# A change to a kernel

A Trainium2 kernel in raw Bass. Each change is traced through the code before it is run; then its result is given, and at the end why.

## The inputs

From the reference program:

~~~python
kernel_name = 'mk_vit_tower_d2_tok_img1024_r4_b74220'
~~~

The reference program's inputs, by name, type and shape:

~~~text
x: float32 [16, 3, 96, 96]
L0_tok_W1: float32 [768, 256]
L0_tok_b1: float32 [256]
L0_tok_W2: float32 [256, 256]
L0_tok_b2: float32 [256]
L0_attn_qkv_w: float32 [256, 768]
L0_attn_qkv_b: float32 [768]
L0_attn_out_w: float32 [256, 256]
L0_attn_out_b: float32 [256]
L0_attn_w1: float32 [256, 1024]
L0_attn_b1: float32 [1024]
L0_attn_w2: float32 [1024, 256]
L0_attn_b2: float32 [256]
L0_attn_g1: float32 [256]
L0_attn_be1: float32 [256]
L0_attn_g2: float32 [256]
L0_attn_be2: float32 [256]
L0_ffn_shared_up: float32 [2, 128, 256]
L0_ffn_shared_down: float32 [2, 256, 128]
L0_ffn_routed_up: float32 [16, 128, 256]
L0_ffn_routed_down: float32 [16, 256, 128]
L0_ffn_router_w: float32 [16, 256]
L1_attn_Wq: float32 [256, 256]
L1_attn_bq: float32 [256]
L1_attn_Wk: float32 [256, 256]
L1_attn_bk: float32 [256]
L1_attn_Wv: float32 [256, 256]
L1_attn_bv: float32 [256]
L1_attn_Wo: float32 [256, 256]
L1_attn_bo: float32 [256]
L1_ffn_in_proj_w: float32 [4, 768, 256]
L1_ffn_in_proj_b: float32 [4, 768]
L1_ffn_out_proj_w: float32 [4, 256, 256]
L1_ffn_out_proj_b: float32 [4, 256]
L1_ffn_ln1_w: float32 [4, 256]
L1_ffn_ln1_b: float32 [4, 256]
L1_ffn_lin1_w: float32 [4, 1024, 256]
L1_ffn_lin1_b: float32 [4, 1024]
L1_ffn_lin2_w: float32 [4, 256, 1024]
L1_ffn_lin2_b: float32 [4, 256]
L1_ffn_ln2_w: float32 [4, 256]
L1_ffn_ln2_b: float32 [4, 256]
L1_ffn_gate_w: float32 [4, 256]
L1_ffn_gate_b: float32 [4]
~~~

## The kernel

This version passes the check below. Parts that the changes do not touch are left out, as marked.

~~~python
from collections import Counter
from contextlib import ExitStack
import numpy as np
import concourse.bass as bass
from concourse import mybir
F32 = mybir.dt.float32
F32R = mybir.dt.float32r
ALU = mybir.AluOpType
ACT = mybir.ActivationFunctionType
AX = mybir.AxisListType
P = 128
D = 256
C = D // P
IMAGES = 16
TOK = 36
HALVES = 2
HI = IMAGES // HALVES
NT = HI * TOK
HD = 16
HC = P // HD
PATCH = 768
KP = PATCH // P
FF = 1024
ROUTED, SHARED, TOPK = 16, 2, 4
EXPERTS, TOP2 = 4, 2
LN_EPS = 1e-5
ATTN_EPS = 1e-6
GROUPS = [(0, 3), (3, 3), (6, 2)]
SLOTS = 3
PITCH = SLOTS * TOK
MARGIN = (SLOTS - 1) * TOK
PADDED = MARGIN + HI * PITCH
TILE = 512
RING = 5
STAGES = 2
RT = 96
RB = NT // RT
UB = 4
WB = 4
HID = 8
def bias_columns():
    names = [("tok_b1", 2), ("tok_b2", 2), ("l0_qk_b", 4), ("l0_out_b", 2), ("l0_b1", 8), ("l0_b2", 2),
             ("g1", 2), ("be1", 2), ("g2", 2), ("be2", 2), ("l1_out_b", 2)]
    for e in range(EXPERTS):
        names += [(f"e{e}_qk_b", 4), (f"e{e}_out_b", 2), (f"e{e}_b1", 8), (f"e{e}_b2", 2),
                  (f"e{e}_g1", 2), (f"e{e}_be1", 2), (f"e{e}_g2", 2), (f"e{e}_be2", 2)]
    at, out = 0, {}
    for name, n in names:
        out[name] = (at, n)
        at += n
    return out, at
TOK_TILES = (PATCH + D) * D // (P * TILE)
ATT_ALONE = 4 * D * D // (P * TILE)
BLOCK_TILES = ATT_ALONE + 2 * D * FF // (P * TILE)
MOE_TILES = SHARED + ROUTED
ATT_TILES = [TOK_TILES] + [TOK_TILES + BLOCK_TILES + MOE_TILES + ATT_ALONE + e * BLOCK_TILES for e in range(EXPERTS)]
K_MEAN = 0
K_BLOCK = K_MEAN + P
K_DELTA = K_BLOCK + PITCH
K_IDENT = K_DELTA + TOK
K_FIRST = K_IDENT + P
K_EYE8 = K_FIRST + RB * ROUTED
K_ONES = K_EYE8 + HI
K_SHAPE = K_ONES + P
def shape_constants():
    k = np.zeros((P, K_SHAPE), np.float32)
    k[:, K_MEAN:K_MEAN + P] = 1.0 / D
    r = np.arange(PITCH)
    k[:PITCH, K_BLOCK:K_BLOCK + PITCH] = r[:, None] // TOK == r[None] // TOK
    k[:PITCH, K_DELTA:K_DELTA + TOK] = r[:, None] % TOK == np.arange(TOK)[None]
    k[:, K_IDENT:K_IDENT + P] = np.eye(P)
    k[:, K_FIRST:K_FIRST + RB * ROUTED] = np.arange(RB * ROUTED) % ROUTED != 0
    k[:HI, K_EYE8:K_EYE8 + HI] = np.eye(HI)
    k[:, K_ONES:K_ONES + P] = 1.0
    return k
def build_tower(nc, patches, weights, biases, vbias, hbias, router, gate, gate_b, constants, out, mixed):
    bcol, nbias = bias_columns()
    tiles = weights.shape[1] // TILE
    with ExitStack() as ctx:
        def sb(name, shape, dt=F32):
            return ctx.enter_context(nc.sbuf_tensor(name, shape, dt))
        def sem(name):
            return ctx.enter_context(nc.semaphore(name))
        u_ring = [ctx.enter_context(nc.psum_tensor(f"u_ring{i}", [P, TILE], F32)) for i in range(UB)]
        w_ring = [ctx.enter_context(nc.psum_tensor(f"w_ring{i}", [P, TILE], F32)) for i in range(WB)]
# ... lines 86 to 100 left out
        t1 = sb("t1", [P, HALVES, C, NT])
# ... lines 102 to 122 left out
        sel_n = sb("sel_n", [RT, 4])
        sel_c = sb("sel_c", [RT, RB * ROUTED])
        top = sb("top", [RT, RB, 8])
        xm = sb("xm", [P, HALVES, C, HI])
        lg1 = sb("lg1", [HI, HALVES, 8])
        gl = sb("gl", [HI, HALVES, EXPERTS])
        ge = sb("ge", [HI, HALVES, EXPERTS])
        top1 = sb("top1", [HI, HALVES, 8])
        wx = sb("wx", [HI, HALVES, EXPERTS, HI])
        wimg = sb("wimg", [P, HALVES, EXPERTS, HI])
        with nc.sbuf_tensor("gb", [P, 2, NT], F32) as gb, \
                nc.sbuf_tensor("gth", [ROUTED, HALVES, NT], F32R) as gth, \
                nc.sbuf_tensor("gtl", [ROUTED, HALVES, NT], F32R) as gtl:
            pass
        qks = sb("qks", [P, C, 3, NT], F32R)
        with nc.sbuf_tensor("patch_raw", [P, HALVES, KP, NT], F32) as patch_raw, \
                nc.sbuf_tensor("patch_h", [P, HALVES, KP, NT], F32R) as patch_h, \
                nc.sbuf_tensor("patch_l", [P, HALVES, KP, NT], F32R) as patch_l:
            pass
        with nc.sbuf_tensor("head_products", [PITCH, 2, HD ** 3], F32) as head_products:
            pass
        qkx = sb("qkx", [P, HC, C, 3, NT], F32R)
        with nc.sbuf_tensor("av", [P, C, HC, NT], F32) as av:
            pass
        hid = sb("hid", [P, HID, 2, NT], F32R)
        k_dma = sem("k_dma")
        patch_dma = [sem(f"patch_dma{hv}") for hv in range(HALVES)]
        stage_dma = [sem(f"stage_dma{i}") for i in range(STAGES)]
        aid_dma = [sem(f"aid_dma{i}") for i in range(STAGES)]
        w_high = sem("w_high")
        w_ready = sem("w_ready")
        w_used = sem("w_used")
        k_ready = sem("k_ready")
        zeroed = sem("zeroed")
        patch_split = sem("patch_split")
        u_full, u_taken = sem("u_full"), sem("u_taken")
        d_full, d_taken = sem("d_full"), sem("d_taken")
        a_split = sem("a_split")
        norm_in = sem("norm_in")
        squared = sem("squared")
        act_out = sem("act_out")
        dve_in = sem("dve_in")
        dve_step = sem("dve_step")
        qk_split = sem("qk_split")
        pads_ready = sem("pads_ready")
        hb_dma = sem("hb_dma")
        ho_ready = sem("ho_ready")
        h_soft = sem("h_soft")
        h_mixed = sem("h_mixed")
        mixed_dma = sem("mixed_dma")
        back_dma = [sem(f"back_dma{i}") for i in range(2)]
        vb_dma = sem("vb_dma")
        qk_dma = [sem(f"qk_dma{c}") for c in range(C)]
        v_split = sem("v_split")
        v_dma = [sem(f"v_dma{c}") for c in range(C)]
        mx_ready = sem("mx_ready")
        r_ready = sem("r_ready")
        ps_ready = sem("ps_ready")
        av_dma = [[sem(f"av_dma{hv}_{c}") for c in range(C)] for hv in range(HALVES)]
        hid_ready = sem("hid_ready")
        hid_used = sem("hid_used")
        gate_ready = sem("gate_ready")
        xm_ready = sem("xm_ready")
        wx_ready = sem("wx_ready")
        out_ready = sem("out_ready")
        out_dma = sem("out_dma")
        flat = "p h c n -> p (h c n)"
        hb = xr[:].rearrange(flat)[:, 0:3 * D]
        hq = t2[0:PITCH].rearrange(flat)[:, 0:4 * D]
        hp = av[0:PITCH].rearrange("p c s n -> p (c s n)")[:, 0:HD ** 3]
        hv_p = head_products
        units = [(hv, g) for hv in range(HALVES) for g in range(len(GROUPS))]
        cube = [HD, HD, HD]
        SHARE = 6
        def value_products(u, heads):
            m, na = GROUPS[units[u][1]][1] * TOK, heads.stop - heads.start
            val = hq[0:m, D * (2 + u % 2):D * (3 + u % 2)].rearrange("p (b d) -> p d b", d=HD)
            shape = [m, na, HD, HD]
            return (hv_p[0:m, u % 2].rearrange("p (a d b) -> p a d b", a=HD, b=HD)[:, heads],
                    (h_s(u).rearrange("p (a b) -> p a b", b=HD)[:, heads].unsqueeze(2).to_broadcast(shape),
                     val.unsqueeze(1).to_broadcast(shape)))
        def h_s(u):
            return e_t[0:GROUPS[units[u][1]][1] * TOK, u % 2, 0:D]
        block = ctx.enter_context(nc.Block())
        def bc(name, i):
            return bias[:, bcol[name][0] + i:bcol[name][0] + i + 1]
        class Tally:
            def __init__(self, eng):
                self.eng, self.n = eng, Counter()
            def up(self, s, by=1):
                self.n[s.name] += by
                return s, by
            def more(self, s, by=1):
                self.n[s.name] += by
                self.eng.wait_ge(s, self.n[s.name])
            def own(self, s):
                self.eng.wait_ge(s, self.n[s.name])
            def room(self, s, used, size):
                if used >= size:
                    self.eng.wait_ge(s, used - size + 1)
        steps = [(hv, c, g) for hv in range(HALVES) for c in range(C) for g in range(len(GROUPS))]
        J, G = len(steps), len(GROUPS)
        ROUNDS = range(-2, J + 1)
        STAGE = {G - 3 + G * c: c for c in range(C)}
        PREPARE = {G - 2 + G * c: c for c in range(C)}
        N2_VAR = -1
        GATE_LOGITS = -2
        OUT_P = 2 * J // 3 + 1
        N1_VAR = OUT_P + 2
        FF_TILES = [("up", 0), ("up", 1), ("down", 0), ("up", 2), ("down", 1), ("down", 2), ("up", 3), ("down", 3)]
        LEAD, BETWEEN = 5, 3
        FF_REST = ([(1, i) for i in range(LEAD)]
                   + [(hv, i) for i in range(LEAD, len(FF_TILES)) for hv in range(HALVES)])
        FF_ORDER = [(0, i) for i in range(LEAD)] + FF_REST
        LATE = 2 * sum(way == "up" for way, _ in FF_TILES[BETWEEN:LEAD])
        made = [(hv, FF_TILES[i][1]) for hv, i in FF_ORDER if FF_TILES[i][0] == "up"]
        eaten = [(hv, FF_TILES[i][1]) for hv, i in FF_ORDER if FF_TILES[i][0] == "down"]
        aided = {blk: [i for i in range(ATT_TILES[blk] + ATT_ALONE + RING, ATT_TILES[blk] + BLOCK_TILES + RING - 1)
                       if i < tiles] for blk in range(1 + EXPERTS)}
        MOE_AHEAD, moe_tile = RING - 2, ATT_TILES[0] + BLOCK_TILES
        moe_aided = {e: moe_tile + e + MOE_AHEAD for e in range(1, MOE_TILES)}
        all_aided = list(range(STAGES)) + [i for blk in aided for i in aided[blk]] + list(moe_aided.values())
        EARLY = range(2, 1 + EXPERTS)
        def u_rounds(softmax, before, base):
            u, out = base + 2 * C + HALVES * before, {}
            for j in ROUNDS:
                if 0 <= j + 1 < J:
                    u += 1
                    out["scores", steps[j + 1][:2]] = u
                u += softmax and 0 <= j < J
                if 0 <= j - 1 < J:
                    hv, c, g = steps[j - 1]
                    u += GROUPS[g][1]
                    out[hv, c] = u
                u += 2 * (j in STAGE) + HALVES * (before and j == N2_VAR) + (j == N1_VAR)
            return out, u + 2
        norm_u, ff_u = HALVES, HALVES * FF // P
        av_full = []
        banks_u = HALVES * C + 2 * norm_u
        for blk in range(1 + EXPERTS):
            products_at, banks_u = u_rounds(blk > 0, blk > 1, banks_u)
            av_full.append(products_at)
            banks_u += ff_u
            if blk == 0:
                banks_u += norm_u + HALVES * (SHARED + 2 * ROUTED) + 2 * norm_u
        @block.gpsimd
        def _(pool):
            def load(i):
                pool.dma_start(stage[:, i % STAGES], weights[:, TILE * i:TILE * (i + 1)]
                               ).then_inc(stage_dma[i % STAGES], 16)
            t = Tally(pool)
            def expand_v(c):
                for s in range(SLOTS):
                    r = slice(TOK * s, TOK * (s + 1))
                    g = sum(ni > s for _, ni in GROUPS)
                    to, come = (ap[:, 0:g].bitcast(F32).rearrange("p g (l d) -> p (g l) d", l=2)[:, :, P * c:P * (c + 1)]
                                for ap in (vm[r, s], vs[r]))
                    pool.dma_start(to, come).then_inc(v_dma[c], 16)
            first_tile = {}
            for blk in range(1 + EXPERTS):
                first_tile[ATT_TILES[blk] + RING] = (blk, 0)
                first_tile[ATT_TILES[blk] + RING + C + 1] = (blk, 1)
            for z in (qpad, kpad):
                nc.gpsimd.memset(z[:].bitcast(F32), 0.0).then_inc(zeroed, 1)
            for i in range(tiles):
                if i == ATT_TILES[0] + 3:
                    pool.wait_ge(u_full, HALVES * C)
                    nc.gpsimd.memset(qkx[:].bitcast(F32), 0.0).then_inc(zeroed, 1)
                if i == ATT_TILES[1] - ATT_ALONE + RING:
                    for u, (hv, g) in enumerate(units):
                        m = GROUPS[g][1] * TOK
                        pool.wait_ge(h_soft, u + 1)
                        mine = HD if u < len(units) - 1 else SHARE
                        p4, args = value_products(u, slice(0, mine))
                        nc.gpsimd.tensor_tensor(p4, *args, ALU.mult).then_inc(h_mixed, 1)
                        if mine == HD:
                            pool.wait_ge(h_mixed, 2 * u + 1)
                            nc.gpsimd.tensor_tensor(p4[..., 0:HD // 2], p4[..., 0:HD // 2], p4[..., HD // 2:],
                                                    ALU.add).then_inc(h_mixed, 1)
                    pool.wait_ge(ho_ready, len(units))
                    nc.gpsimd.memset(qkx[:].bitcast(F32).rearrange("p s c i n -> p (s c i n)")[:, 0:2 * HD ** 3], 0.0
                                     ).then_inc(zeroed, 1)
                if i in first_tile:
                    blk, part = first_tile[i]
                    if part == 0:
                        t.more(v_split)
                        for c in range(C):
                            expand_v(c)
                        t.more(v_split)
                        pool.wait_ge(u_taken, av_full[blk][0, 0])
                        expand_v(0)
                    else:
                        pool.wait_ge(u_taken, av_full[blk][0, 1])
                        expand_v(1)
                raw = stage[:, i % STAGES]
                if i in all_aided:
                    t.more(w_high)
                else:
                    t.more(stage_dma[i % STAGES], 16)
                    if i >= RING:
                        pool.wait_ge(w_used, i - RING + 1)
                    nc.gpsimd.tensor_copy(wh[:, i % RING], raw).then_inc(w_ready, 1)
                    pool.wait_ge(w_ready, 2 * i + 1)
                nc.gpsimd.tensor_tensor(wl[:, i % RING], raw, wh[:, i % RING].bitcast(F32),
                                        ALU.subtract).then_inc(w_ready, 1 + (i in all_aided))
                if i + STAGES < tiles and i + STAGES not in all_aided:
                    pool.wait_ge(w_ready, 2 * (i + 1))
                    load(i + STAGES)
        @block.sync
        def _(sp):
            t = Tally(sp)
            for i in range(STAGES):
                sp.dma_start(stage[:, i], weights[:, TILE * i:TILE * (i + 1)]).then_inc(aid_dma[i], 16)
            sp.dma_start(patch_raw[:, 0], patches[0]).then_inc(patch_dma[0], 16)
            for dst, src in ((kshape, constants), (bias, biases), (rt_raw, router), (gt, gate)):
                sp.dma_start(dst[:], src).then_inc(k_dma, 16)
            sp.dma_start(gtb[:], gate_b.partition_broadcast(P)).then_inc(k_dma, 16)
            sp.dma_start(patch_raw[:, 1], patches[1]).then_inc(patch_dma[1], 16)
            sp.dma_start(vb[:, 0], vbias[0].partition_broadcast(P)).then_inc(vb_dma, 16)
            for n in range(1 + EXPERTS):
# ... lines 343 to 357 left out
                def extract(blk, hv, c):
                    sp.wait_ge(u_taken, av_full[blk][hv, c])
                    for s in range(HC):
                        r = slice(HD * s, HD * (s + 1))
                        sp.dma_start(t1[r, hv, c], av[r, c, s]).then_inc(av_dma[hv][c], 16)
                if n == 1:
                    sp.wait_ge(zeroed, 4)
                def expand(c, scored=None):
                    t.more(qk_split)
                    if scored:
                        sp.wait_ge(u_taken, scored)
                    for s in range(HC):
                        r = slice(HD * s, HD * (s + 1))
                        sp.dma_start(qkx[r, s, c].bitcast(F32), qks[r, c].bitcast(F32)).then_inc(qk_dma[c], 16)
# ... lines 372 to 382 left out
                for i in aided[n] + (list(moe_aided.values()) if n == 0 else []):
                    if n + 1 in EARLY and i == aided[n][-1]:
                        expand(0)
                    sp.wait_ge(w_ready, 2 * (i - STAGES + 1))
# ... lines 387 to 393 left out
        def _(pe):
            t = Tally(pe)
            n = Counter()
            def u_bank():
                t.room(u_taken, n["u"], UB)
                n["u"] += 1
                return u_ring[(n["u"] - 1) % UB]
            def d_bank():
                t.room(d_taken, n["d"], WB)
                n["d"] += 1
                return w_ring[(n["d"] - 1) % WB]
            def product(o, lhs, rhs, start, stop):
                first = nc.tensor.matmul(o, lhs[0], rhs[0], start=start, stop=False)
                second = nc.tensor.matmul(o, lhs[0], rhs[1], start=False, stop=False)
                if n["tiles_done"]:
                    first.then_inc(w_used, n["tiles_done"])
                    n["tiles_done"] = 0
                if n["hid_done"]:
                    second.then_inc(hid_used, n["hid_done"])
                    n["hid_done"] = 0
                return nc.tensor.matmul(o, lhs[1], rhs[0], start=False, stop=stop)
            def tile(i):
                pe.wait_ge(w_ready, 2 * (n["tile"] + i + 1))
                return (n["tile"] + i) % RING
            def done(k):
                n["tile"] += k
                n["tiles_done"] += k
            def w(s, col, width=P):
                return wh[:, s, col:col + width], wl[:, s, col:col + width]
            def a(hv, k, cols=slice(0, NT)):
                return ah[:, hv, k, cols], al[:, hv, k, cols]
            def feature_mean(o, src, full):
                for k in range(C):
                    last = nc.tensor.matmul(o[:, 0:NT], kshape[:, K_MEAN:K_MEAN + P], src[:, k],
                                            start=(k == 0), stop=(k == C - 1))
                last.then_inc(full, 1)
            def mean(src, hv, added=None):
                if added:
                    pe.wait_ge(d_taken, added)
                else:
                    t.more(norm_in)
                feature_mean(d_bank(), src[:, hv], d_full)
            def variance(hv):
                t.more(squared)
                feature_mean(u_bank(), t2[:, hv], u_full)
            def norms(src, residual):
                ends = [n["d"] - C * (HALVES - 1 - hv) if residual else None for hv in range(HALVES)]
                for hv in range(HALVES):
                    mean(src, hv, ends[hv])
                for hv in range(HALVES):
                    variance(hv)
            def linear2(hv, s, bank, full):
                for m in range(2):
                    o = bank()[:, 0:NT]
                    for k in range(C):
                        last = product(o, w(s, P * (2 * m + k)), a(hv, k), k == 0, k == C - 1)
                    last.then_inc(full, 1)
                return last
            def prepare(hv, c, with_v=True, with_qk=True, ahead=0):
                if with_qk:
                    if c == 0:
                        t.more(a_split)
                    for i in range(2):
# ... lines 457 to 459 left out
                        last.then_inc(u_full, 1)
                if c == 0 and with_v:
                    s = tile(2)
                    for i0, ni in GROUPS:
# ... lines 464 to 468 left out
            def image_logits():
                t.more(xm_ready)
                for hv in range(HALVES):
                    o = d_bank()[0:HI, 0:EXPERTS]
                    for k in range(C):
                        last = nc.tensor.matmul(o, xm[:, hv, k], gt[:, EXPERTS * k:EXPERTS * (k + 1)],
                                                start=(k == 0), stop=(k == C - 1))
                    last.then_inc(d_full, 1)
            def spread_gates():
                t.more(wx_ready)
                for hv in range(HALVES):
                    nc.tensor.matmul(d_bank()[:, 0:EXPERTS * HI], kshape[0:HI, K_ONES:K_ONES + P],
                                     wx[:, hv].rearrange("i e j -> i (e j)"), start=True, stop=True).then_inc(d_full, 1)
            def attention(blk):
                softmax, before = blk > 0, blk > 1
                first, xr_before = n["tile"], n["d"]
                scores = {}
                def out_proj(hv):
                    t.more(a_split)
                    n["tile"] = first + 3
                    linear2(hv, tile(0), d_bank, d_full)
                    n["tile"] = first
                    return n["d"]
                def images(step):
                    hv, c, g = step
                    i0, ni = GROUPS[g]
                    for i in range(ni):
                        at = PITCH * (i0 + i) + MARGIN - TOK * i
                        yield (slice(at, at + ni * TOK), slice(TOK * (i0 + i), TOK * (i0 + i + 1)),
                               i == 0, i == ni - 1)
# ... lines 499 to 507 left out
                for j in ROUNDS:
                    if j + 2 < J:
                        hv, c, g = steps[j + 2]
                        r = slice(0, GROUPS[g][1] * TOK)
                        if g == 0 and softmax:
                            t.more(pads_ready)
                            t.more(qk_dma[c], 16 * HC)
                        if softmax:
                            o = d_bank()[r, 0:HC * TOK]
                            for padded, own, start, stop in images(steps[j + 2]):
                                last = nc.tensor.matmul(o, qpad[:, c, padded], qkx[:, :, c, 2, own], start=start, stop=stop)
                            last.then_inc(d_full, 1)
                    if 0 <= j + 1 < J:
                        hv, c, g = steps[j + 1]
                        r = slice(0, GROUPS[g][1] * TOK)
                        if g == 0 and not softmax:
                            t.more(pads_ready)
                            t.more(qk_dma[c], 16 * HC)
                        o = u_bank()[r, 0:HC * TOK]
                        for padded, own, start, stop in images(steps[j + 1]):
                            last = product(o, (kpad[:, 0, c, padded], kpad[:, 1, c, padded]),
                                           (qkx[:, :, c, 0, own], qkx[:, :, c, 1, own]), start, stop and not softmax)
                        if softmax:
                            t.more(mx_ready)
                            last = nc.tensor.matmul(o, block_w[r, r], mx[r, (j + 1) % 2], start=False, stop=True)
                        last.then_inc(u_full, 1)
                        scores[j + 1] = n["u"]
                    if 0 <= j < J:
                        r = slice(0, GROUPS[steps[j][2]][1] * TOK)
                        pe.wait_ge(u_taken, scores[j])
                        o = (u_bank() if softmax else d_bank())[r, 0:HC * TOK]
                        nc.tensor.matmul(o, kshape[r, K_BLOCK:K_BLOCK + r.stop], e_t[r, j % 2], start=True, stop=True
                                         ).then_inc(u_full if softmax else d_full, 1)
                    if 0 <= j - 1 < J:
                        hv, c, g = steps[j - 1]
# ... lines 543 to 547 left out
                        for i in range(ni):
                            o = u_bank()[:, 0:HC * TOK]
                            product(o, (vm[r, i, g, P * c:P * (c + 1)], vm[r, i, g, D + P * c:D + P * (c + 1)]),
                                    (eh[r, (j - 1) % 3], el[r, (j - 1) % 3]), True, True
                                    ).then_inc(u_full, 1)
                    if j in STAGE:
                        prepare(1, STAGE[j], with_v=False)
                    if j in PREPARE:
                        prepare(1, PREPARE[j], with_qk=False)
                        if PREPARE[j] == C - 1:
                            n["tiles_done"] += 3
                    if before and j == N2_VAR:
                        for hv in range(HALVES):
                            variance(hv)
                    if blk == 1 and j == GATE_LOGITS:
                        image_logits()
                    if blk == 1 and j == GATE_LOGITS + 2:
                        spread_gates()
                    if j == OUT_P:
# ... lines 567 to 591 left out
                for hv, i in FF_REST:
                    if (hv, i) == (0, len(FF_TILES) - 1) and blk + 1 in EARLY:
                        prepare(0, 0, with_v=False, ahead=len(FF_TILES))
                    ff(hv, i)
                end()
            def feed_forward():
                acc, before = {}, t.n[hid_ready.name]
                slots = {pair: 2 * k for k, pair in enumerate(made)}
                def fold(hv):
                    acc[hv] = [d_bank() for _ in range(C)]
                def tile_products(hv, i):
# ... lines 603 to 606 left out
                    else:
                        for b in range(2):
                            block = slots[hv, p] + b
                            pe.wait_ge(hid_ready, before + block + 1)
                            for m in range(C):
                                last = product(acc[hv][m][:, 0:NT], w(s, P * (2 * b + m)),
                                               (hid[:, block % HID, 0], hid[:, block % HID, 1]),
                                               p == 0 and b == 0, p == len(FF_TILES) // 2 - 1 and b == 1)
                                if p == len(FF_TILES) // 2 - 1 and b == 1:
                                    last.then_inc(d_full, 1)
                            n["hid_done"] += 1
                    if hv == HALVES - 1:
                        n["tiles_done"] += 1
                def end():
                    n["tile"] += len(FF_TILES)
                    n["hid"] += 2 * len(made)
                    t.up(hid_ready, 2 * len(made))
                return tile_products, fold, end
            def back(u):
                if u >= 0:
                    m = GROUPS[units[u][1]][1] * TOK
                    t.more(back_dma[u % 2], 16)
                    for c in range(C):
                        nc.tensor.transpose(d_bank()[:, 0:m], rs[0:m, u % 2, P * c:P * (c + 1)],
                                            kshape[0:m, K_IDENT:K_IDENT + m]).then_inc(d_full, 1)
# ... lines 632 to 671 left out
            E = SHARED + ROUTED
            for e in range(E + 1):
                if e < E:
                    s = tile(1 if e else 0)
                    for hv in range(HALVES):
# ... lines 677 to 680 left out
                        if e >= SHARED:
                            if e == SHARED and hv == 0:
                                pe.wait_ge(d_taken, gates)
                            r = e - SHARED
# ... lines 685 to 727 left out
        def _(act):
            t = Tally(act)
            n = Counter()
            def bank():
                t.more(u_full)
                n["u"] += 1
                return u_ring[(n["u"] - 1) % UB]
            def rsqrt(hv):
                o = bank()[:, 0:NT]
                nc.scalar.activation(rstd[:, hv], o, ACT.Ln, bias=eps_t[:, 0:1]).then_inc(*t.up(u_taken))
                t.own(u_taken)
                nc.scalar.activation(rstd[:, hv], rstd[:, hv], ACT.Exp, scale=-0.5).then_inc(*t.up(r_ready))
            def squares(hv, mean_taken=d_taken, _one=1):
                t.more(dve_in)
                for c, s in enumerate((mean_taken, squared)):
                    nc.scalar.activation(t2[:, hv, c], t1[:, hv, c], ACT.Square).then_inc(s, 1)
            def affine(hv, g, b):
                t.more(dve_in)
                for c in range(C):
                    last = nc.scalar.activation(ah[:, hv, c], t2[:, hv, c], ACT.Identity,
                                                scale=bc(g, c), bias=bc(b, c))
                last.then_inc(*t.up(act_out))
            def norms(g=None, b=None):
                for hv in range(HALVES):
                    squares(hv)
                for hv in range(HALVES):
                    rsqrt(hv)
                if g:
                    for hv in range(HALVES):
                        affine(hv, g, b)
            def round_tile(i):
                t.more(aid_dma[i % STAGES], 16)
                if i >= RING:
                    act.wait_ge(w_used, i - RING + 1)
                nc.scalar.activation(wh[:, i % RING], stage[:, i % STAGES], ACT.Copy).then_inc(w_high, 1)
            def attention(blk, qk_bias, norm1, before, f, b1):
                softmax = blk > 0
                def prepare(hv, c, qk_bias=qk_bias):
                    for i, dst in ((0, t1), (1, t2)):
                        o = bank()[:, 0:NT]
                        nc.scalar.activation(dst[:, hv, c], o, ACT.Identity, bias=bc(qk_bias, 2 * i + c)
                                             ).then_inc(*t.up(u_taken))
                    if not softmax:
                        for _m in range(2):
                            t.more(dve_in)
                            nc.scalar.activation(xr[:, hv, c], xr[:, hv, c], ACT.Exp).then_inc(*t.up(act_out))
# ... lines 774 to 783 left out
                for j in ROUNDS:
                    if j == N1_VAR:
                        squares(0)
                    if 0 <= j + 1 < J:
# ... lines 788 to 790 left out
                        n["e"] += 1
                        score_f, sc = (ACT.Exp, HD ** -0.5) if softmax else (ACT.Identity, 1.0)
                        nc.scalar.activation(e_t[r, (j + 1) % 2], o, score_f, scale=sc).then_inc(*t.up(u_taken))
                    if softmax and 0 <= j < J:
                        r = slice(0, GROUPS[steps[j][2]][1] * TOK)
                        o = bank()[r, 0:HC * TOK]
# ... lines 797 to 800 left out
                    if 0 <= j - 1 < J:
# ... lines 802 to 807 left out
                        for i in range(ni):
                            o = bank()[:, 0:HC * TOK].rearrange("p (s q) -> p s q", q=TOK)
                            at = TOK * (i0 + i)
                            nc.scalar.activation(av[:, c, :, at:at + TOK], o, ACT.Copy
                                                 ).then_inc(*t.up(u_taken))
                    if blk == 1 and j == GATE_LOGITS + 1:
                        for hv in range(HALVES):
                            t.more(dve_in)
                            nc.scalar.activation(ge[:, hv], gl[:, hv], ACT.Exp).then_inc(*t.up(act_out))
                    if j in STAGE:
                        prepare(1, STAGE[j])
                    if before and j == N2_VAR:
                        for hv in range(HALVES):
                            rsqrt(hv)
# ... lines 822 to 825 left out
                def hiddens(k):
                    for _ in range(k):
                        hidden(f, todo.pop(0))
# ... lines 829 to 832 left out
                hiddens(LATE)
                if not softmax:
                    nc.scalar.preload_act_table_set("natural_log_exp_and_others")
                rsqrt(1)
# ... lines 837 to 847 left out
            def hidden(f, b):
                o = bank()[:, 0:NT]
                t.room(hid_ready, n["hf"], 2)
                nc.scalar.activation(hf[:, n["hf"] % 2], o, f, **({"bias": b} if b is not None else {})
                                     ).then_inc(*t.up(u_taken))
                n["hf"] += 1
# ... lines 854 to 888 left out
        def _(dve):
# ... lines 890 to 892 left out
            def step(ins):
                ins.then_inc(*t.up(dve_step))
                t.own(dve_step)
            def tell(ins, s):
                ins.then_inc(*t.up(s))
                t.own(s)
            def banks(k=1):
                n["u"] += k
            def taken():
                n["u"] += 1
                dve.wait_ge(u_taken, n["u"])
            def bank():
                t.more(d_full)
                n["d"] += 1
                return w_ring[(n["d"] - 1) % WB]
            def take(ins):
                ins.then_inc(*t.up(d_taken))
                t.own(d_taken)
            def split(src, hv):
                step(v.tensor_copy(ah[:, hv], src))
                tell(v.tensor_tensor(al[:, hv], src, ah[:, hv].bitcast(F32), ALU.subtract), a_split)
            def affine(dst, hv, g, b):
                for c in range(C):
                    step(v.tensor_scalar(dst[:, hv, c], t2[:, hv, c], bc(g, c), bc(b, c), ALU.mult, ALU.add))
            def low(src, hv, g, b):
                affine(src, hv, g, b)
                t.more(act_out)
                tell(v.tensor_tensor(al[:, hv], src[:, hv], ah[:, hv].bitcast(F32), ALU.subtract), a_split)
            def center(src, hv, from_u=False):
                if from_u:
                    n["u"] += 1
                    dve.wait_ge(u_full, n["u"])
                    o = u_ring[(n["u"] - 1) % UB][:, 0:NT]
                else:
                    o = bank()[:, 0:NT]
                    t.up(d_taken)
                tell(v.tensor_tensor(t1[:, hv], src[:, hv], o.unsqueeze(1).to_broadcast([P, C, NT]), ALU.subtract),
                     dve_in)
            def normal(dst, hv, s=None):
                t.more(r_ready)
                ins = v.tensor_tensor(dst[:, hv], t1[:, hv], rstd[:, hv].unsqueeze(1).to_broadcast([P, C, NT]), ALU.mult)
                if s is not None:
                    tell(ins, s)
                else:
                    step(ins)
            def norms(src, dst, g=None, b=None, last=False, then=None):
                for hv in range(HALVES):
                    center(src, hv)
                banks(HALVES)
                for hv in range(HALVES):
                    normal(t2 if g else dst, hv, then if last or not g else dve_in)
                if g:
                    for hv in range(HALVES):
                        (affine if last else low)(dst, hv, g, b)
            def residual(dst, src, b, halves=range(HALVES)):
                for hv in halves:
                    for c in range(C):
                        o = bank()[:, 0:NT]
                        if b:
                            take(v.scalar_tensor_tensor(dst[:, hv, c], o, bc(b, c), src[:, hv, c], ALU.add, ALU.add))
                        else:
                            take(v.tensor_tensor(dst[:, hv, c], o, src[:, hv, c], ALU.add))
            def gated(e, hv):
                for c in range(C):
                    step(v.tensor_tensor(by_image(rstd[:])[:, c], by_image(xr[:, hv])[:, c],
                                         wimg[:, hv, e].unsqueeze(2).to_broadcast([P, HI, TOK]), ALU.mult))
                last = v.tensor_tensor(h[:, hv], h[:, hv], rstd[:], ALU.add)
                if e == EXPERTS - 1:
                    tell(last, out_ready)
                else:
                    step(last)
            def images(ap):
                return ap[:, :, MARGIN:PADDED].rearrange("p c (i w) -> p c i w", w=PITCH)[:, :, :, 0:TOK]
            def by_image(ap):
                return ap.rearrange("p c (i q) -> p c i q", q=TOK)
            def image_gates(stage):
                for hv in range(HALVES):
                    if stage == 0:
                        step(v.tensor_reduce(xm[:, hv], by_image(x[:, hv]), AX.X, ALU.add))
                        ins = v.tensor_scalar(xm[:, hv], xm[:, hv], 1.0 / TOK, None, ALU.mult)
                        if hv:
                            tell(ins, xm_ready)
                        else:
                            step(ins)
                    if stage == 1:
                        step(v.memset(lg1[:, hv], -3e38))
                        take(v.tensor_tensor(lg1[:, hv, 0:EXPERTS], bank()[0:HI, 0:EXPERTS], gtb[0:HI], ALU.add))
                        step(v.max(top1[:, hv], lg1[:, hv]))
                        tell(v.tensor_scalar(gl[:, hv], lg1[:, hv, 0:EXPERTS], top1[:, hv, 0:1], None, ALU.subtract),
                             dve_in)
                    if stage == 2:
                        t.more(act_out)
                        ex, total = ge[:, hv], sel_n[0:HI, 0:1]
                        step(v.tensor_reduce(total, ex, AX.X, ALU.add))
                        step(v.reciprocal(total, total))
                        step(v.tensor_scalar(ex, ex, total, None, ALU.mult))
                        keep = select(lg1[:, hv, 0:EXPERTS], top1[:, hv:hv + 1, TOP2 - 1:TOP2],
                                      kshape[0:HI, K_FIRST:K_FIRST + EXPERTS], TOP2, HI, 1, EXPERTS,
                                      sm[0:HI, 0:2 * EXPERTS].rearrange("p (a n) -> p a n", a=2))
                        step(v.tensor_tensor(keep, keep, ex, ALU.mult))
                        ins = v.tensor_tensor(wx[:, hv], keep.unsqueeze(2).to_broadcast([HI, EXPERTS, HI]),
                                              kshape[0:HI, K_EYE8:K_EYE8 + HI].unsqueeze(1)
                                              .to_broadcast([HI, EXPERTS, HI]), ALU.mult)
                        if hv:
                            tell(ins, wx_ready)
                        else:
                            step(ins)
                    if stage == 3:
                        o = bank()[:, 0:EXPERTS * HI].rearrange("p (e i) -> p e i", i=HI)
                        take(v.tensor_copy(wimg[:, hv], o))
            def attention(softmax, src, blk, res, out_b, norm_dst, norm1):
                before = blk > 1
                def prepare(hv, c, with_v=True, with_qk=True):
                    if with_qk:
                        stage_qk(hv, c)
                        pad_qk(hv, c)
                    if with_v and c == 0:
                        prepare_v(hv)
                def stage_qk(hv, c):
                    banks(2)
                    dve.wait_ge(u_taken, n["u"])
                    q, k, ex = t1[:, hv, c], t2[:, hv, c], xr[:, hv, c]
                    if not softmax:
                        for m in (q, k):
                            tell(v.tensor_scalar(ex, m, 0.0, None, ALU.min), dve_in)
                            t.more(act_out)
                            step(v.scalar_tensor_tensor(m, m, 0.0, ex, ALU.max, ALU.add))
                    if n["att", c]:
                        dve.wait_ge(qk_dma[c], 16 * HC * n["att", c])
                    n["att", c] += 1
                    step(v.tensor_copy(qks[:, c, 0], q))
                    step(v.tensor_copy(qks[:, c, 2], k))
                    tell(v.tensor_tensor(qks[:, c, 1], q, qks[:, c, 0].bitcast(F32), ALU.subtract), qk_split)
                def pad_qk(hv, c):
                    q, k = t1[:, hv, c], t2[:, hv, c]
                    row = lambda ap: ap.rearrange("p (i q) -> p i q", q=TOK)
                    v.tensor_copy(images(kpad[:, 0])[:, c], row(k))
                    ins = v.tensor_tensor(images(kpad[:, 1])[:, c], row(k), row(qks[:, c, 2].bitcast(F32)), ALU.subtract)
                    if softmax:
                        ins = v.tensor_copy(images(qpad)[:, c], row(q))
                    tell(ins, pads_ready)
                def prepare_v(hv):
                    dve.wait_ge(vb_dma, 16 * (blk + 1))
                    for d in range(C):
                        if n["vs"]:
                            dve.wait_ge(v_dma[d], 16 * SLOTS * n["vs"])
                    n["vs"] += 1
                    for g, (i0, ni) in enumerate(GROUPS):
                        r = slice(0, ni * TOK)
                        o = bank()[r, 0:D]
                        take(v.tensor_tensor(vf[r], o, vb[r, blk % 2], ALU.add))
                        step(v.tensor_copy(vs[r, g, 0:D], vf[r]))
                        last = v.tensor_tensor(vs[r, g, D:2 * D], vf[r], vs[r, g, 0:D].bitcast(F32), ALU.subtract)
                        if g < len(GROUPS) - 1:
                            step(last)
                    tell(last, v_split)
                def own_products(hv):
                    for c in range(C):
                        t.more(av_dma[hv][c], 16 * HC)
                    split(t1[:, hv], hv)
                if softmax and blk not in EARLY:
                    split(src[:, 0], 0)
                if blk not in EARLY:
                    prepare(0, 0)
                prepare(0, 1)
                if before:
                    for hv in range(HALVES):
                        center(xr, hv, from_u=True)
                if blk in EARLY:
                    prepare(0, 0, with_qk=False)
                for j in ROUNDS:
                    if blk == 1 and 0 <= j - GATE_LOGITS < 4:
                        image_gates(j - GATE_LOGITS)
                    if before and j == N2_VAR + 1:
                        for hv in range(HALVES):
                            normal(t2, hv)
                            affine(xr, hv, f"e{blk - 2}_g2", f"e{blk - 2}_be2")
                    if before and j == N2_VAR + 2:
                        for hv in range(HALVES):
                            gated(blk - 2, hv)
                    if j == OUT_P:
                        own_products(0)
                    if j == OUT_P + 1:
                        residual(xr, res, out_b, [0])
                    if j == N1_VAR:
                        center(xr, 0)
                    if j == N1_VAR + 1:
                        normal(t2, 0, dve_in)
                    if softmax and j + 2 < J:
                        m = GROUPS[steps[j + 2][2]][1] * TOK
                        lim = shift[0:m, j % 2]
                        o = bank()[0:m, 0:HC * TOK].rearrange("p (s k) -> p s k", k=TOK)
                        v.tensor_reduce(lim, o, AX.X, ALU.max, negate=True).then_inc(*t.up(d_taken))
                    banks(0 <= j + 1 < J)
                    scores_u = n["u"]
                    if 0 <= j < J:
                        r = slice(0, GROUPS[steps[j][2]][1] * TOK)
                        i = j % 2
                        if softmax:
                            banks()
                            t.more(r_ready)
                        else:
                            o = bank()[r, 0:HC * TOK]
                            take(v.tensor_scalar(rs[r, i], o, ATTN_EPS, None, ALU.max))
                            step(v.reciprocal(rs[r, i], rs[r, i]))
                        v.tensor_tensor(e_t[r, i], e_t[r, i], rs[r, i], ALU.mult).then_inc(*t.up(dve_step))
                    if softmax and j + 2 < J:
                        t.own(d_taken)
                        v.tensor_tensor(mx[0:m, j % 2],
                                        kshape[0:m, K_DELTA:K_DELTA + TOK].unsqueeze(1).to_broadcast([m, HC, TOK]),
                                        lim.unsqueeze(2).to_broadcast([m, HC, TOK]), ALU.mult
                                        ).then_inc(*t.up(mx_ready))
                    if 0 <= j < J:
                        t.own(dve_step)
                        step(v.tensor_copy(eh[r, j % 3], e_t[r, i]))
                        tell(v.tensor_tensor(el[r, j % 3], e_t[r, i], eh[r, j % 3].bitcast(F32), ALU.subtract), ps_ready)
                    if 0 <= j - 1 < J:
                        banks(GROUPS[steps[j - 1][2]][1])
                    if j in STAGE:
                        if softmax and STAGE[j] == 0:
                            split(src[:, 1], 1)
                        stage_qk(1, STAGE[j])
                    if j in PREPARE:
                        dve.wait_ge(u_taken, scores_u)
                        pad_qk(1, PREPARE[j])
                        prepare(1, PREPARE[j], with_qk=False)
                    if before and j == N2_VAR:
                        banks(HALVES)
                    if j == N1_VAR:
                        banks()
                low(norm_dst, 0, *norm1)
                first, blocks = n["hid"], iter(range(2 * len(made)))
                def hiddens(k):
                    for _ in range(k):
                        b = next(blocks)
                        used = first - 1 if b < HID else first + 2 * eaten.index(made[(b - HID) // 2]) + b % 2
                        hidden(False, b % HID, used)
                dve.wait_ge(av_dma[1][0], t.n[av_dma[1][0].name] + 16 * HC)
                hiddens(4)
                own_products(1)
                residual(xr, res, out_b, [1])
                center(xr, 1, from_u=True)
                hiddens(LATE)
                banks()
                normal(t2, 1, dve_in)
                low(norm_dst, 1, *norm1)
                hiddens(2 * len(made) - 6 - LATE)
                if blk + 1 in EARLY:
                    split(src[:, 0], 0)
                hiddens(2)
                if blk + 1 in EARLY:
                    prepare(0, 0, with_v=False)
            def hidden(by_gate, slot=None, used=None):
                taken()
                i = n["hid"] % 2
                if by_gate:
                    taken()
                    step(v.tensor_tensor(hf[:, i], hf[:, i], gb[:, n["gb"] % 2], ALU.mult))
                    n["gb"] += 1
                if slot is None:
                    slot, used = n["hid"] % HID, n["hid"] - HID
                if used >= 0:
                    dve.wait_ge(hid_used, used + 1)
                n["hid"] += 1
                step(v.tensor_copy(hid[:, slot, 0], hf[:, i]))
                tell(v.tensor_tensor(hid[:, slot, 1], hf[:, i], hid[:, slot, 0].bitcast(F32), ALU.subtract), hid_ready)
            def select(values, least, first, count, m, nb, ne, work):
                view = values.rearrange("p (b e) -> p b e", e=ne)
                lim = least.to_broadcast([m, nb, ne])
                w3 = [work[:, i].rearrange("p (b e) -> p b e", e=ne) for i in range(2)]
                step(v.tensor_tensor(w3[0], view, lim, ALU.is_gt))
                step(v.tensor_tensor(w3[1], view, lim, ALU.is_equal))
                step(v.tensor_reduce(sel_n[0:m, 0:nb], w3[0], AX.X, ALU.add))
                step(v.tensor_tensor_scan(sel_c[0:m, 0:nb * ne], first, work[:, 1], 0.0, ALU.mult, ALU.add))
                c3 = sel_c[0:m, 0:nb * ne].rearrange("p (b e) -> p b e", e=ne)
                step(v.tensor_tensor(c3, c3, sel_n[0:m, 0:nb].unsqueeze(2).to_broadcast([m, nb, ne]), ALU.add))
                step(v.scalar_tensor_tensor(work[:, 1], sel_c[0:m, 0:nb * ne], float(count), work[:, 1],
                                            ALU.is_le, ALU.mult))
                step(v.tensor_tensor(work[:, 0], work[:, 0], work[:, 1], ALU.add))
                return work[:, 0]
            def mixed_out(u):
                m = GROUPS[units[u][1]][1] * TOK
                n["groups"] += 1
                if n["groups"] > 1:
                    dve.wait_ge(mixed_dma, 16 * n["images"])
                n["images"] += GROUPS[units[u][1]][1]
                left = HD // 2
                if u == len(units) - 1:
                    left = HD
                    p4, args = value_products(u, slice(SHARE, HD))
                    step(v.tensor_tensor(p4, *args, ALU.mult))
                dve.wait_ge(h_mixed, 2 * (u + 1) - (left == HD))
                tell(v.tensor_reduce(vf[0:m].rearrange("p (a d) -> p a d", d=HD),
                                     hv_p[0:m, u % 2].rearrange("p (a d b) -> p a d b", a=HD, b=HD)[..., 0:left],
                                     AX.X, ALU.add), ho_ready)
            def over_heads(u):
                m = GROUPS[units[u][1]][1] * TOK
                own = [0, D, D * (2 + u % 2)]
                if u >= 2:
                    dve.wait_ge(h_mixed, 2 * (u - 2) + 1)
                for i, at in enumerate(own):
                    take(v.tensor_tensor(hq[0:m, at:at + D], bank()[0:m, 0:D], hb[0:m, D * i:D * (i + 1)], ALU.add))
                q, k = (hq[0:m, D * i:D * (i + 1)].rearrange("p (a d) -> p a d", d=HD) for i in range(2))
                p4 = hp[0:m].rearrange("p (a b d) -> p a b d", a=HD, b=HD)
                s3 = h_s(u).rearrange("p (a b) -> p a b", b=HD)
                lim = shift[0:m].rearrange("p i s -> p (i s)")
                step(v.tensor_tensor(p4, q.unsqueeze(2).to_broadcast([m] + cube),
                                     k.unsqueeze(1).to_broadcast([m] + cube), ALU.mult))
                step(v.tensor_reduce(s3, p4, AX.X, ALU.add))
                step(v.tensor_reduce(lim, s3, AX.X, ALU.max))
                tell(v.tensor_tensor(s3, s3, lim.unsqueeze(2).to_broadcast([m, HD, HD]), ALU.subtract), dve_in)
                if u >= 2:
                    mixed_out(u - 2)
                t.more(act_out)
                step(v.tensor_reduce(lim, s3, AX.X, ALU.add))
                step(v.reciprocal(lim, lim))
                tell(v.tensor_tensor(s3, s3, lim.unsqueeze(2).to_broadcast([m, HD, HD]), ALU.mult), h_soft)
            def heads_back(u):
                if u >= 0:
                    hv, g = units[u]
                    i0, ni = GROUPS[g]
                    for c in range(C):
                        take(v.tensor_copy(t1[:, hv, c, TOK * i0:TOK * (i0 + ni)], bank()[:, 0:ni * TOK]))
            def split_patches(hv):
                dve.wait_ge(patch_dma[hv], 16)
                step(v.tensor_copy(patch_h[:, hv], patch_raw[:, hv]))
                tell(v.tensor_tensor(patch_l[:, hv], patch_raw[:, hv], patch_h[:, hv].bitcast(F32), ALU.subtract),
                     patch_split)
# ... lines 1221 to 1229 left out
            for hv in range(HALVES):
                banks(C)
                dve.wait_ge(u_taken, n["u"])
                split(t1[:, hv], hv)
            for hv in range(HALVES):
                for c in range(C):
# ... lines 1236 to 1244 left out
            for hv in range(HALVES):
                split(x[:, hv], hv)
            for hv in range(HALVES):
                o = bank()[0:RT, 0:RB * ROUTED]
# ... lines 1249 to 1272 left out
            for hv in range(HALVES):
                split(x[:, hv], hv)
            dve.wait_ge(hb_dma, 16)
            for u in range(len(units)):
# ... lines 1277 to 1282 left out
            for hv in range(HALVES):
                split(t1[:, hv], hv)
            residual(h, h, "l1_out_b")
            norms(h, x)
# ... lines 1287 to 1293 left out
def blocks(w, order):
    k, m = w.shape[0] // P, w.shape[1] // P
    b = w.reshape(k, P, m, P)
    return b.transpose((1, 2, 0, 3) if order == "mk" else (1, 0, 2, 3)).reshape(P, -1)
def expert_pairs(w1, w2):
    a, b = blocks(w1, "mk"), blocks(w2, "km")
    order = [(a, 0), (a, 1), (b, 0), (a, 2), (b, 1), (b, 2), (a, 3), (b, 3)]
    return [m[:, TILE * p:TILE * (p + 1)] for m, p in order]
def attention_weights(wq, wk, wv, wo):
    return [blocks(wq, "mk"), blocks(wk, "mk"), blocks(wv, "km"), blocks(wo, "mk")]
def kernel(**inputs):
# ... lines 1305 to 1349 left out
    args = [nc.dram_tensor(k, v.shape, mybir.dt.from_np(v.dtype), kind="ExternalInput").ap()
            for k, v in arrays.items()]
    out = nc.dram_tensor("out", (HALVES, P, C, NT), F32, kind="ExternalOutput").ap()
    mixed = nc.dram_tensor("mixed", (IMAGES, HD, TOK, HD), F32, kind="Internal").ap()
# ... lines 1354 to 1357 left out
def blocks_narrow(w):
    return w.reshape(C, P, -1).transpose(1, 0, 2).reshape(P, -1)
~~~

## The check

Each version is built for the chip and then run in the instruction-level simulator with its race detector on. The run must end, and the outputs must be finite and agree with the reference within bounds. A version can fail by a data race, a semaphore race, a deadlock, NaN or inf, wrong values, a read of memory that it has not written, or a refusal by the build. The simulator fills memory that was never written with NaN and refuses most reads of bytes that still belong to an earlier tile. The race detector takes semaphore waits and drains, with what follows from them, as order. Queue order serves between TensorE's matmuls and transposes, except in the row-tile case below; on another engine it does not order a compute instruction's write after an earlier compute instruction's read, whatever the distance. It also counts as data races, when nothing orders them, two engines on one PSUM bank and 32-partition quadrant, reads included; two matmuls from different row tiles of one tiling mode into one bank and quadrant; and two Pool instructions in which different Q7 cores both read or both write the same 16 partitions, the cores being counted from each operand's start partition. A wait on an engine's compute instruction covers its earlier compute instructions. Most reads of SBUF or PSUM bytes last written under another tensor's name are refused, padding included.

## Change 1, to the kernel above

~~~diff
--- before.py
+++ after.py
@@ -225,6 +225,7 @@
         ROUNDS = range(-2, J + 1)
         STAGE = {G - 3 + G * c: c for c in range(C)}
         PREPARE = {G - 2 + G * c: c for c in range(C)}
+        X_SPLIT = -2
         N2_VAR = -1
         GATE_LOGITS = -2
         OUT_P = 2 * J // 3 + 1
@@ -1063,6 +1064,8 @@
                 for j in ROUNDS:
                     if blk == 1 and 0 <= j - GATE_LOGITS < 4:
                         image_gates(j - GATE_LOGITS)
+                    if softmax and j == X_SPLIT:
+                        split(src[:, 1], 1)
                     if before and j == N2_VAR + 1:
                         for hv in range(HALVES):
                             normal(t2, hv)
@@ -1109,8 +1112,6 @@
                     if 0 <= j - 1 < J:
                         banks(GROUPS[steps[j - 1][2]][1])
                     if j in STAGE:
-                        if softmax and STAGE[j] == 0:
-                            split(src[:, 1], 1)
                         stage_qk(1, STAGE[j])
                     if j in PREPARE:
                         dve.wait_ge(u_taken, scores_u)
~~~

### Trace

1. Hunks in order.
 - A new constant `X_SPLIT = -2`, a Python number only.
 - In the vector `attention`, `if softmax and j == X_SPLIT: split(src[:, 1], 1)` is added after `image_gates`. It writes `ah[:, 1]` and `al[:, 1]`, reads `src[:, 1]`, and raises `dve_step` and `a_split`.
 - The same call is removed from `if j in STAGE`, where it ran before `stage_qk(1, 0)`.

2. Trips. There are J = 2·2·3 = 12 steps, G = 3, and `ROUNDS` is -2 to 12. `STAGE = {0: 0, 3: 1}`, so the removed call ran at j = 0. It now runs at j = -2. Each softmax block still makes the call once.

3. Does the count of `a_split` still match? On TensorE, `prepare(hv, 0)` does `t.more(a_split)` once per half, then `out_proj` does so again. Vector raises it for `src[:, 0]`, then `src[:, 1]`, then `own_products(0)` at OUT_P = 9. No other raise lies between j = -2 and j = 0, so the order is unchanged and all raises come from one engine. The counts agree.

4. Is `ah[:, 1]` still being read at j = -2? In blocks 2 to 4 its last readers are the previous block's "up" products. Every `hidden` calls `taken()`, which waits on `u_taken`; ScalarE raises that after `u_full`, so those products are complete. Before block 1, `residual(h, h, "l1_out_b")` waits on `d_full` for the products of both halves. Nothing printed reads `ah[:, 1]` between j = -2 and j = 0. This overwrite is ordered.

5. Is `src[:, 1]` ready? The call passing `src` is left out. The printed vector work at j = -2 to 0 writes `t2`, `xr`, `mx`, `e_t`, `eh` and similar, with `x` only read by `image_gates`. No new write to the source shows. Operands keep their forms and memory.

6. Waits that left j = 0: the `step` wait on `dve_step` and the `tell` wait on `a_split`. Locally, `tell(..., ps_ready)` just before already waits for all earlier vector instructions, so `stage_qk(1, 0)` is not exposed on its own engine.

7. What did the late `a_split` order on other engines? At j = 0 TensorE runs `prepare(1, STAGE[j], with_v=False)`, waiting for that raise, and then raises `u_full`. ScalarE's `prepare(1, 0)` takes the banks and writes `dst[:, hv, c]`: `t1[:, 1, 0]`, then `t2[:, 1, 0]`. In blocks 2 to 4, vector at j = `N2_VAR + 1` = 0 runs `normal(t2, hv)` and `affine(xr, hv, ...)` for both halves: it reads `t1[:, 1]`, then writes and reads `t2[:, 1]`. Formerly the split came after these in the same trip, so a_split, TensorE, u_full, ScalarE ordered the overwrite. Now the raise comes two trips earlier. Does anything else replace that order?

8. Candidates at j = 0.
 - `mx_ready`: TensorE scores step j+1 = 1, whose `mx` vector made at j = -1. This precedes the normals.
 - `d_bank()`: the score product for step 2 needs a bank freed four uses earlier. The three value banks of `prepare_v` and the scores of steps 0 and 1 precede it, so it needs only the second value bank.
 - `u_bank()` and `pe.wait_ge(u_taken, scores[0])`: freed by ScalarE, not by vector.
 - `qk_dma` and `pads_ready`: waited for only at g = 0; at j = 0 the steps are 2 and 1, so neither applies.
 - `ps_ready`: the average product for j-1 = -1 does not run.
 - `r_ready`: raised by ScalarE at j = -1 for vector, which is the opposite direction.

9. Part of ScalarE's score code and part of TensorE's `prepare` are left out. The score at j = 0 is the block's second use of the two `e_t` slots; reuse of slot 1 concerns the preceding block. ScalarE's printed assignments in `prepare` contain only the bank wait. The removed raise is the visible order for these bytes.

10. Middle trip: at j = 3, `stage_qk(1, 1)` has its partner `prepare(1, 1)` writing `t1[:, 1, 1]`. TensorE at j = 2 and 3 consumes `mx` of steps 3 and 4, made at j = 1 and 2, after the normals. That half is covered. Block 1 has `before` false, so no conflict there; block 0 does not run the split.

11. Weighing: in block 2 at j = 0, ScalarE may overwrite `t1[:, 1, 0]` while vector's `normal(t2, 1)` still has to read it, and both write `t2[:, 1, 0]`. VectorE and ScalarE have separate instruction streams, joined only by semaphores, as the Trainium skill's architecture page states. Wrong values could follow, but the unordered accesses come first. The forecast is a data race.

Verdict before the run: it fails with a data race (chance of passing: 6 in 100).

### Result

The version failed with a data race.

~~~text
RaceCondition: Single-core race (core 0)
WRITE(t1) without proper synchronization with prior op READ(t1) which is DVE instruction #686, but this WRITE is only synchronized with DVE instructions through #682.
Prior Instruction I-9365 : DVE TensorTensor wait:S[r_ready]>=28 out=[dt.float32@t2_set+576:[[1152, 128], [1, 576]]] in=[dt.float32@t1_set+576:[[1152, 128], [1, 576]], dt.float32@rstd_set+288:[[576, 128], [0, 2], [1, 288]]] op=AluOpType.mult  update:S[dve_step]++1
Current Instruction I-6837 : ACT Activation wait:S[u_full]>=248 out=[dt.float32@t1_set+576:[[1152, 128], [1, 288]]] in=[dt.float32@u_ring3_set:[[512, 128], [1, 288]], dt.float32@bias_set+54:[[126, 128], [1, 1]], 1, 0] func=ActivationFunctionType.Identity  update:S[u_taken]++1
~~~

## Trying a fix

Step 7 found it: VectorE #686, `normal(t2, 1)`, reads `t1_set+576`, half 1; ScalarE's Activation after `u_full`>=248 overwrites it, ordered only through #682. The repair must put TensorE's `prepare(1, 0)` behind both affines; `d_taken` of step 2's score, raised after them, supplies that.

~~~diff
--- before.py
+++ after.py
@@ -553,4 +553,6 @@
                                     ).then_inc(u_full, 1)
                     if j in STAGE:
+                        if before and STAGE[j] == 0:
+                            pe.wait_ge(d_taken, n["d"])
                         prepare(1, STAGE[j], with_v=False)
                     if j in PREPARE:
~~~

At j = 0 the last `d_bank()` holds step 2's score. VectorE reduces it after both normals and affines, so its `d_taken` orders the ScalarE writes to `t1` and `t2` through TensorE and `u_full`. That reduction needs nothing from `prepare(1, 0)`, so no cycle shows, and no count changes. The early split stays. Left-out lines could still hide a different `d_taken` tally or another order that the old `a_split` supplied; that risk is modest. Chance of passing: 88 in 100.

The patched version passed the check.

The run confirms that the race is gone with the split still at j = -2; the patched version was not run on a chip. The wait cures the fault: it adds a real order between VectorE and ScalarE, through TensorE. It covers slightly more than the affines, since step 2's score reduction must also finish before `prepare(1, 0)` in blocks 2 to 4. Block 1 keeps its full early start. The try says that the repair must put TensorE's `prepare(1, 0)` behind the affines. Only ScalarE's writes have to come behind them, so a wait in ScalarE's stream before its `prepare(1, STAGE[j])` could give the order too; that was not tried.

## Why change 1 failed

The deciding rule is that engines are ordered only by semaphores; it comes from the Trainium skill's architecture page. Before the change, the raise of `a_split` at the end of trip j = 0 protected `t1` and `t2`, although the call `split(src[:, 1], 1)` names neither.

A chip has the same missing order, so ScalarE could overwrite `t1` before it is read; whether it would in a given execution is not run.

The trace in hindsight. The forecast was right. Step 7 decided it, and step 8 went through the other candidates. The message settles the `t1` pair and shows that no left-out line restored the order. Recounted: J = 12, `STAGE` = {0: 0, 3: 1}, OUT_P = 9, and `mx` of step 1 made at j = -1. Step 9 leaned on partly omitted code and said so. The `t2` overlap in step 11 is a further consequence of the same early raise; the message does not report it. The patched version orders it too, because the `d_taken` raise that it waits for follows both affines.

To carry over. When a call that raises a semaphore is moved earlier, list what its old position let the waiting engines, and the engines that wait on those in turn, assume, including buffers the call never touches, such as `t1` behind `a_split` here.
